# A change to a kernel

A Trainium2 kernel in Tile for eight cores. Each change is traced through the code before it is run; then its result is given, and at the end why.

## The inputs

From the reference program:

~~~python
kernel_name = 'mk_hybrid_d1_jaxref_r8_6f90a3'
~~~

The reference program's inputs, by name, type and shape, before any split over the cores:

~~~text
L0_attn_a_x: bfloat16 [4, 1024, 128]
L0_attn_a_w_attn: bfloat16 [256, 128]
L0_attn_a_b_attn: bfloat16 [256]
L0_attn_a_w_k2: bfloat16 [128, 128]
L0_attn_a_b_k2: bfloat16 [128]
L0_attn_a_w_proj: bfloat16 [128, 128]
L0_attn_a_b_proj: bfloat16 [128]
L0_attn_b_W_in: bfloat16 [128, 512]
L0_attn_b_conv_w: bfloat16 [256, 1, 4]
L0_attn_b_conv_b: bfloat16 [256]
L0_attn_b_W_x: bfloat16 [256, 96]
L0_attn_b_W_dt: bfloat16 [64, 256]
L0_attn_b_b_dt: bfloat16 [256]
L0_attn_b_A_log: bfloat16 [256, 16]
L0_attn_b_D: bfloat16 [256]
L0_attn_b_W_out: bfloat16 [256, 128]
L0_ffn_sw1: bfloat16 [128, 256]
L0_ffn_sw2: bfloat16 [128, 256]
L0_ffn_sw3: bfloat16 [256, 128]
L0_ffn_ew1: bfloat16 [8, 128, 256]
L0_ffn_ew2: bfloat16 [8, 128, 256]
L0_ffn_ew3: bfloat16 [8, 256, 128]
L0_ffn_rw: bfloat16 [128, 8]
L0_ffn_rb: bfloat16 [8]
~~~

## The kernel

This version passes the check below. Parts that the changes do not touch are left out, as marked.

~~~python
import contextlib
import numpy as np
from concourse import mybir, bass
from concourse.libnrt import PhysicalAddress
from concourse.kernels.custom_comms.operand import DstId, remote_transfer
from concourse.kernels.custom_comms.subchip_allgather import plan
A = mybir.ActivationFunctionType
O = mybir.AluOpType
BF, HF, F32, U32 = mybir.dt.bfloat16, mybir.dt.float16, mybir.dt.float32, mybir.dt.uint32
T, D = 1024, 128
LS = [256, 512, 256]
NCH = len(LS)
ST = [sum(LS[:c]) for c in range(NCH)]
SC = 8.0 ** -0.5
def input_shard_spec():
    return {
        "L0_attn_a_x": (("core_a", "core_b"), None, None),
        "L0_attn_a_w_k2": ("hbm", None),
        "L0_attn_a_b_k2": ("hbm",),
        "L0_attn_b_W_dt": (None, "hbm"),
        "L0_attn_b_b_dt": ("hbm",),
        "L0_attn_b_A_log": ("hbm", None),
        "L0_attn_b_D": ("hbm",),
    }
class K:
    pass
def kernel(tc, ins, outs):
    nc = tc.nc
    V, S, G, PE = nc.vector, nc.scalar, nc.gpsimd, nc.tensor
    i_ = lambda n: ins["L0_" + n]
    k = K()
    with contextlib.ExitStack() as st:
        P = st.enter_context(tc.sbuf_pool(name="sb", bufs=1))
        PS = st.enter_context(tc.psum_pool(name="ps", bufs=1))
        DR = st.enter_context(tc.tile_pool(name="dr", bufs=1, space=bass.MemoryType.DRAM))
        def sb(name, shape, dt=HF, bufs=1):
            return P.tile(shape, dt, tag=name, name=name, bufs=bufs)
        def pt_(tag, bufs, shape=None, dt=F32):
            return PS.tile(shape or [128, 512], dt, tag=tag, name=tag, bufs=bufs)
        def pv():
            return pt_("pv", 1)
        def ab(dt=F32):
            return pt_("ab", 6, [128, 512] if dt == F32 else [128, 1024], dt)
        def acc():
            return pt_("acc", 1)
        def exp_table():
            if k.table != "exp":
                S.preload_act_table_set("natural_log_exp_and_others")
                k.table = "exp"
        def silu_table():
            if k.table != "silu":
                S.preload_act_table_set("silu_and_others")
                k.table = "silu"
# ... lines 54 to 61 left out
        def send(slot, src_of, dst_of):
            for arm in tc.SwitchCoreId([mybir.EngineType.Pool], n=128):
                me = plan(2, 0)[arm.pa.phys]
                tr = []
                for d, w in enumerate(me.writes):
                    pa = PhysicalAddress.from_phys(w.dst)
                    tr.append(remote_transfer(
                        dst_ids=[DstId(rid=pa.rid, pnc=pa.pnc)], dma_engine_mask=w.engines,
                        remote_sem=cc.sems[slot].sem, src=src_of(d), dst=dst_of(me.rank)))
                cc.remote_dma_fused(tr)
# ... lines 72 to 189 left out
        def rstd(mv, ve, n, act=False):
            if act:
                exp_table()
                S.activation(ve[:, 0:n], mv[:, 0:n, 1], A.Ln, bias=epsc[:])
                S.activation(ve[:, 0:n], ve[:, 0:n], A.Exp, scale=-0.5)
                return
            V.tensor_scalar(ve[:, 0:n], mv[:, 0:n, 1], 1e-5, None, op0=O.add)
            G.tensor_tensor(ve[:, 0:n], ve[:, 0:n], nhalf[:, 0:n], op=O.pow)
        wpad = sb("wpad", [128, 3, 256], BF)
        selb = sb("selb", [64, 256], BF)
        def weights():
            V.tensor_copy(selb[:], sel)
            k.wps = ab(), ab()
            for m in range(3):
                PE.matmul(k.wps[m // 2][:, (m % 2) * 256:(m % 2) * 256 + 256], lhsT=wnat[:, m, :], rhs=selb[:], start=True, stop=True)
        def weights2():
            V.tensor_copy(wpad[:, 0:2, :].rearrange("p a b -> p (a b)"), k.wps[0][:])
            S.copy(wpad[:, 2, :], k.wps[1][:, 0:256])
        bcol = sb("bcol", [128, 2, 3], F32)
        bt = sb("bt", [128, 2], F32)
        def biases():
            ps = ab()
            for g in range(2):
                PE.matmul(ps[:, 3 * g:3 * g + 3], lhsT=selb[:, g * 128:(g + 1) * 128], rhs=bnat[:], start=(g == 0), stop=(g == 1))
            V.tensor_copy(bcol[:], ps[:, 0:6].rearrange("p (g m) -> p g m", g=2))
            V.tensor_scalar(bcol[:, :, 1], bcol[:, :, 1], row8, None, op0=O.add)
            V.tensor_scalar(bt[:], bcol[:, :, 2], 0.01 * SC, None, op0=O.mult)
# ... lines 217 to 220 left out
        def bound1():
            V.tensor_tensor(sq[:], wnat[:, 0:2, :], wnat[:, 0:2, :], op=O.mult)
            V.tensor_reduce(nr_[:], sq[:], axis=mybir.AxisListType.X, op=O.add)
            G.tensor_tensor(nr_[:], nr_[:], half[:], op=O.pow)
        def bound2():
            ba_ = sb("ba_", [64, 2], F32)
            pr_ = sb("pr_", [64, 1], F32)
            V.scalar_tensor_tensor(ba_[:], bnat[:, 0:2], -1.0, bnat[:, 0:2], op0=O.mult, op1=O.max)
            V.scalar_tensor_tensor(nr_[:], nr_[:], 11.32, ba_[:], op0=O.mult, op1=O.add)
            V.tensor_tensor(pr_[:], nr_[:, 0:1], nr_[:, 1:2], op=O.mult)
            k.pr = pr_
        def bound3():
            pr_ = k.pr
            mb = sb("mb", [1, 1], F32)
            fl = sb("fl", [1, 1], mybir.dt.int32)
            ps = ab()
            PE.matmul(ps[0:1, 0:8], lhsT=pr_[:], rhs=headsel, start=True, stop=True)
            V.tensor_reduce(mb[:], ps[0:1, 0:8], axis=mybir.AxisListType.X, op=O.max)
            V.tensor_scalar(fl[:], mb[:], 60.0 / SC, None, op0=O.is_gt)
            k.fl = fl
        def flag():
            k.flag = nc.values_load(k.fl[0:1, 0:1], engines=(mybir.EngineType.PE, mybir.EngineType.DVE), min_val=0, max_val=1)
        def true_max(cs):
            with tc.If(k.flag > 0):
                nm = sb("nm", [128, 8, 32], HF)
                mrow = sb("mrow", [128, 8, 2], F32)
                ps, pt = ab(), ab(HF)
                V.memset(nm[:], 0.0)
                for t in range(ST[cs[0]] // 128, (ST[cs[-1]] + LS[cs[-1]]) // 128):
                    ts = slice(t * 128, t * 128 + 128)
                    w = (t + 1) * 128
                    for h in range(8):
                        g, j = h // 4, h % 4
                        rows = slice(32 * j, 32 * j + 8)
                        for i, o in enumerate(range(0, w, 512)):
                            n = min(512, w - o)
                            PE.matmul(ps[:, 0:n], lhsT=qT[rows, g, ts], rhs=kT[rows, g, o:o + n], start=True, stop=True, tile_position=(32 * j, 0))
                            if o + n == w:
                                V.scalar_tensor_tensor(ps[:, n - 128:n], strict, -1e30, ps[:, n - 128:n], op0=O.mult, op1=O.add)
                            V.tensor_reduce(mrow[:, h, i:i + 1], ps[:, 0:n], axis=mybir.AxisListType.X, op=O.max)
                    if w > 512:
                        V.tensor_tensor(mrow[:, :, 0], mrow[:, :, 0], mrow[:, :, 1], op=O.max)
                    V.tensor_scalar(nm[:, :, 8], mrow[:, :, 0], -1.0, None, op0=O.mult)
                    for g in range(2):
                        PE.transpose(pt[:, g * 128:(g + 1) * 128], nm[:, 4 * g:4 * g + 4, :].rearrange("p j i -> p (j i)"), idh)
                    V.tensor_tensor(qT[:, :, ts], qT[:, :, ts], pt[:, 0:256].rearrange("p (g t) -> p g t", g=2), op=O.add)
        xn = sb("xn", [128, 8, D])
        xnT = sb("xnT", [128, T + 1])
        qT = sb("qT", [128, 2, T])
        kT = sb("kT", [128, 2, T])
        qaT = sb("qaT", [128, 2, T])
        kaT = sb("kaT", [128, 2, T])
        katok = sb("katok", [128, 8, 256])
        vsh = sb("vsh", [128, 8, 64])
        k.S = None
        xst = sb("xst", [128, 8, 6], F32)
        xmv = sb("xmv", [128, 8, 2], F32)
        xve = sb("xve", [128, 8], F32)
        def xstats(lo, hi):
            a, b = lo // 128, hi // 128
            for t in range(a, b):
                V.bn_stats(xst[:, t, :], xt[:, t, :])
            for t in range(a, b):
                V.bn_aggr(xmv[:, t, :], xst[:, t, :])
        def xrstd(lo, hi):
            a, b = lo // 128, hi // 128
            rstd(xmv[:, a:b], xve[:, a:b], b - a)
        def xapply(lo, hi):
            a, n = lo // 128, (hi - lo) // 128
            ps = ab(HF)
            for t in range(a, a + n):
                V.tensor_scalar(xn[:, t, :], xt[:, t, :], xmv[:, t, 0:1], xve[:, t:t + 1], op0=O.subtract, op1=O.mult)
            for t in range(n):
                PE.transpose(ps[:, t * 128:(t + 1) * 128], xn[:, a + t, :], idh)
            V.tensor_copy(xnT[:, lo:hi], ps[:, 0:hi - lo])
        def qk(lo, hi, dve=False):
            w = hi - lo
            for g in range(2):
                gs = slice(g * 128, g * 128 + 128)
                p1 = ab()
                PE.matmul(p1[:, 0:w], lhsT=wpad[:, 0, gs], rhs=xnT[:, lo:hi], start=True, stop=True)
                V.tensor_scalar(qT[:, g, lo:hi], p1[:, 0:w], bcol[:, g, 0:1], None, op0=O.add)
                p1 = ab()
                PE.matmul(p1[:, 0:w], lhsT=wpad[:, 1, gs], rhs=xnT[:, lo:hi], start=True, stop=True)
                if dve:
                    V.tensor_scalar(kT[:, g, lo:hi], p1[:, 0:w], bcol[:, g, 1:2], None, op0=O.add)
                else:
                    S.activation(kT[:, g, lo:hi], p1[:, 0:w], A.Identity, bias=bcol[:, g, 1:2])
        def vproj(lo, hi):
            ps = ab()
            a, n = lo // 128, (hi - lo) // 128
            for t in range(n):
                PE.matmul(ps[:, t * 64:(t + 1) * 64], lhsT=xnT[:, lo + t * 128:lo + t * 128 + 128], rhs=vsel[:], start=(t == 0), stop=(t == n - 1))
            V.tensor_copy(vaug[:, a:a + n, :, 0:8], ps[:, 0:n * 64].rearrange("p (t h i) -> p t h i", t=n, h=8))
        def qaka(lo, hi):
            w = hi - lo
            for g in range(2):
                gs = slice(g * 128, g * 128 + 128)
                V.scalar_tensor_tensor(qaT[:, g, lo:hi], qT[:, g, lo:hi], 0.02, qT[:, g, lo:hi], op0=O.mult, op1=O.min)
                p2 = ab()
                PE.matmul(p2[:, 0:w], lhsT=wpad[:, 2, gs], rhs=xnT[:, lo:hi], start=True, stop=True)
                S.activation(kaT[:, g, lo:hi], p2[:, 0:w], A.Tanh, bias=bt[:, g:g + 1], scale=0.01 * SC)
                V.tensor_scalar(kaT[:, g, lo:hi], kaT[:, g, lo:hi], 0.5 * SC, 0.5 * SC, op0=O.mult, op1=O.add)
        def vshift(ts):
            ps = ab()
            for t in ts:
                o = t * 128 + 1
                PE.matmul(ps[:, (t - ts[0]) * 64:(t - ts[0] + 1) * 64], lhsT=xnT[:, o:o + 128], rhs=vsel[:], start=(t == ts[0]), stop=(t == ts[-1]))
            n = len(ts)
            V.tensor_copy(vsh[:, ts[0]:ts[0] + n, :], ps[:, 0:n * 64].rearrange("p (t f) -> p t f", t=n))
        def katoks(lo, hi, bank=None):
            a, n = lo // 128, (hi - lo) // 128
            for g in range(2):
                ps = pt_("acc", 1, [128, 1024], HF) if bank else ab(HF)
                for t in range(n):
                    PE.transpose(ps[:, t * 128:(t + 1) * 128], kaT[:, g, lo + t * 128:lo + t * 128 + 128], idh)
                V.tensor_copy(katok[:, a:a + n, g * 128:(g + 1) * 128], ps[:, 0:n * 128].rearrange("p (t f) -> p t f", t=n))
        class Attn:
            def __init__(self, c):
                self.c, self.kb0, self.L, self.s0 = c, ST[c] // 128, LS[c], ST[c]
                kb0 = self.kb0
                if LS[c] == 512:
                    packs = [[(kb, 0)] for kb in range(kb0)] + [[(kb0, 0)], [(kb0 + 1, 1), (kb0 + 3, 3)], [(kb0 + 2, 2)]]
                else:
                    packs = [[(kb, 0), (kb + 1, 0)] for kb in range(0, kb0, 2)] + [[(kb0, 0), (kb0 + 1, 1)]]
                self.work = [(g, pk) for g in range(2) for pk in packs]
                self.i = 0
                self.pend = []
                self.y = [None, None]
                self.late = []
            def score(self):
                c, L, s0 = self.c, self.L, self.s0
                g, pk = self.work[self.i]
                self.i += 1
                off, segs = 0, []
                for kb, dq in pk:
                    segs.append((kb, dq, off, L - 128 * dq))
                    off += L - 128 * dq
                pts = [sb("pt", [128, 2, 512], BF, 4) for _ in range(2)]
                s_ = [ab() for _ in range(4)]
                for kb, dq, o, w in segs:
                    for j in range(4):
                        rows = slice(32 * j, 32 * j + 32)
                        PE.matmul(s_[j][:, o:o + w], lhsT=kT[rows, g, kb * 128:kb * 128 + 128],
                                  rhs=qT[rows, g, s0 + 128 * dq:s0 + L], start=True, stop=True, tile_position=(32 * j, 0))
                for j in range(4):
                    S.activation(pts[j // 2][:, j % 2, 0:off], s_[j][:, 0:off], A.Exp, scale=SC)
                for pt in pts:
                    for kb, dq, o, w in segs:
                        if kb >= self.kb0:
                            G.affine_select(out=pt[:, :, o:o + 128], in_=pt[:, :, o:o + 128], pattern=[[0, 2], [1, 128]],
                                            compare_op=O.is_ge, fill=0.0, base=0, channel_multiplier=-1)
                self.pend.append((g, pts, segs))
            def pvmm(self):
                g, pts, segs = self.pend.pop(0)
                first = self.y[g] is None
                if first:
                    self.y[g] = pv()
                last = self.kb0 + 2 if self.L == 512 else self.kb0 + 1
                for kb, dq, o, w in segs:
                    for j in range(4):
                        PE.matmul(self.y[g][32 * j:32 * j + 32, 128 * dq:self.L], lhsT=vaug[:, kb, 4 * g + j, :], rhs=pts[j // 2][:, j % 2, o:o + w],
                                  start=first, stop=(kb == last), tile_position=(0, 32 * j))
                    first = False
                if segs[-1][0] == last:
                    self.late.append(lambda: self.finish(g))
            def fin(self):
                while self.late:
                    self.late.pop(0)()
            def fin1(self):
                late, self.late = self.late, []
                for f in late:
                    f()
            def step(self, n=1):
                for _ in range(n):
                    if self.i < len(self.work):
                        if k.table == "silu":
                            exp_table()
                        self.score()
                        self.fin1()
                        if len(self.pend) > 1:
                            self.pvmm()
                    elif self.pend:
                        self.fin1()
                        self.pvmm()
                    else:
                        self.fin1()
            def gen(self):
                while self.i < len(self.work) or self.pend or self.late:
                    self.step(1)
                    yield
            def finish(self, g):
                kb0, L, n = self.kb0, self.L, self.L // 128
                ysb = sb("ysb", [128, 512], F32, 2)
                V.tensor_copy(ysb[:, 0:L], self.y[g][:, 0:L])
                ytp = ab()
                for t in range(n):
                    PE.transpose(ytp[:, t * 128:(t + 1) * 128], ysb[:, t * 128:(t + 1) * 128], idf)
                self.late.append(lambda: self.finish2(g, ytp))
            def finish2(self, g, ytp):
                kb0, L, n = self.kb0, self.L, self.L // 128
                rec = sb("rec", [128, 4, 4], F32, 2)
                yt4 = ytp[:, 0:L].rearrange("p (t j i) -> p t j i", t=n, j=4)
                V.reciprocal(rec[:, 0:n], yt4[:, :, :, 8])
                tsl = slice(kb0, kb0 + n)
                V.tensor_tensor(yar[:, tsl, 4 * g:4 * g + 4, 0:8], yt4[:, :, :, 0:8], rec[:, 0:n].unsqueeze(3).to_broadcast([128, n, 4, 8]), op=O.mult)
                V.tensor_tensor(eau[:, tsl, 4 * g:4 * g + 4, 0:8], vsh[:, tsl].rearrange("p t (h i) -> p t h i", h=8)[:, :, 4 * g:4 * g + 4],
                                yar[:, tsl, 4 * g:4 * g + 4, 0:8], op=O.subtract)
        def ma_gen(c):
            LO = LS[c] // 2
            ysend = sb(f"ysend{c % 2}", [128, 2, 2, LO], HF, 1)
            mas = {}
            def scores(tp, jj):
                if jj == 0:
                    mas[tp] = sb("w4", [128, 4, 512], HF, 4)[:].rearrange("p j (a q) -> p j a q", q=128)
                s_ = acc() if c == 1 and jj % 2 == 0 else ab()
                rows = slice(32 * jj, 32 * jj + 8)
                for tt in range(2):
                    t = ST[c] // 128 + 2 * tp + tt
                    ts = slice(t * 128, t * 128 + 128)
                    for g in range(2):
                        PE.matmul(s_[:, tt * 256 + g * 128:tt * 256 + g * 128 + 128], lhsT=kaT[rows, g, ts], rhs=qaT[rows, g, ts],
                                  start=True, stop=True, tile_position=(rows.start, 0))
                sv = s_[:].rearrange("p (a q) -> p a q", q=128)
                mo = mas[tp][:, jj]
                if c == 2 and jj % 2:
                    S.copy(mo, sv)
                    G.affine_select(out=mo, in_=mo, pattern=[[0, 4], [1, 128]], compare_op=O.is_gt, fill=0.0, base=0, channel_multiplier=-1)
                else:
                    V.tensor_tensor(mo, sv, strict.unsqueeze(1).to_broadcast([128, 4, 128]), op=O.mult)
            for tp in range(LS[c] // 256):
                for jj in range(4):
                    scores(tp, jj)
                    if c == 1 or jj % 2:
                        yield
            for tp in range(LS[c] // 256):
                yT = acc()
                ma = mas[tp]
                for tt in range(2):
                    t = ST[c] // 128 + 2 * tp + tt
                    ts = slice(t * 128, t * 128 + 128)
                    sn = None
                    if t < 7:
                        sp = ab()
                        for g in range(2):
                            so = sp[:, g * 128:g * 128 + 128]
                            PE.matmul(so, lhsT=katok[:, t, g * 128:g * 128 + 128], rhs=eau[:, t, 4 * g:4 * g + 4, :].rearrange("p j i -> p (j i)"), start=(g == 0), stop=(g == 1 and k.S is None))
                            if k.S is not None:
                                PE.matmul(so, lhsT=idh, rhs=k.S[:, g, :], start=False, stop=(g == 1))
                        sn = sb("Sst", [128, 2, 128], HF, 3)
                        V.tensor_tensor(sn[:], sp[:, 0:256].rearrange("p (g f) -> p g f", g=2), blockm.unsqueeze(1).to_broadcast([128, 2, 128]), op=O.mult)
                    for g in range(2):
                        yo = yT[:, g * 256 + tt * 128:g * 256 + tt * 128 + 128]
                        PE.matmul(yo, lhsT=yar[:, t, 4 * g:4 * g + 4, :].rearrange("p j i -> p (j i)"), rhs=idh, start=(tt == 0 and g == 0), stop=False)
                        for j in range(4):
                            PE.matmul(yo[32 * j:32 * j + 32], lhsT=eau[:, t, 4 * g + j, :], rhs=ma[:, j, tt * 2 + g, :], start=False, stop=(tt == 1 and g == 1 and t == 0), tile_position=(0, 32 * j))
                    if k.S is not None:
                        for g in range(2):
                            yo = yT[:, g * 256 + tt * 128:g * 256 + tt * 128 + 128]
                            PE.matmul(yo, lhsT=k.S[:, g, :], rhs=qaT[:, g, ts], start=False, stop=(tt == 1 and g == 1))
                    if sn is not None:
                        k.S = sn
                    yield
                if LO == 128:
                    V.tensor_copy(ysend[:].rearrange("p h g t -> p g h t"), yT[:].rearrange("p (g h t) -> p g h t", g=2, h=2))
                else:
                    V.tensor_copy(ysend[:, tp], yT[:].rearrange("p (g t) -> p g t", g=2))
                yield
            send(c, lambda d: ysend[:, d], lambda s: yfull[c][:, s])
        x1, x2, x3 = [[sb(f"x{i}_{c}", [128, LS[c] // 256, D], F32) for c in range(NCH)] for i in (1, 2, 3)]
        x4 = [sb(f"x4_{c}", [128, LS[c] // 256, D], BF) for c in range(NCH)]
        wpp = sb("wpp", [128, 4, 128], BF)
        bprh = sb("bprh", [1, D], BF)
        fl_ = lambda t: t[:].rearrange("p t d -> p (t d)")
        def proj(c):
            n = LS[c] // 256
            cc.wait_inc(cc.sems[c], 16, acquire=[yfull[c][:]], expected_ns=2500)
            ps = ab()
            for t in range(n):
                o = ps[:, t * 128:(t + 1) * 128]
                PE.matmul(o, lhsT=ones[:, 0:128], rhs=bprh[:], start=(t == 0), stop=False)
                for s in range(2):
                    for g in range(2):
                        PE.matmul(o, lhsT=yfull[c][:, s, g, t * 128:(t + 1) * 128], rhs=wpp[:, 2 * s + g, :], start=False, stop=(t == n - 1 and s == 1 and g == 1))
            V.tensor_tensor(fl_(x1[c]), ps[:, 0:n * 128], fl_(xo[c]), op=O.add)
        def normT(tiles, xT, act=False):
            n = len(tiles)
            xf = sb("xf", [128, 2, D], HF, 2)
            stt = sb("stt", [128, 2, 6], F32, 3)
            mv = sb("mv", [128, 2, 2], F32, 3)
            ve = sb("ve", [128, 2], F32, 3)
            for t, x_ in enumerate(tiles):
                V.bn_stats(stt[:, t, :], x_)
            for t in range(n):
                V.bn_aggr(mv[:, t, :], stt[:, t, :])
            rstd(mv, ve, n, act)
            yield
            for t, x_ in enumerate(tiles):
                V.tensor_scalar(xf[:, t, :], x_, mv[:, t, 0:1], ve[:, t:t + 1], op0=O.subtract, op1=O.mult)
            ps = ab(HF)
            for t in range(n):
                PE.transpose(ps[:, t * 128:(t + 1) * 128], xf[:, t, :], idh)
            yield
            V.tensor_copy(xT[:, 0:n * 128], ps[:, 0:n * 128])
        EXP = [8] + list(range(8))
        class FFN:
            def __init__(self, tiles, act=False, alt=False, pool=False):
                self.act, self.alt, self.pool = act, alt, pool
                self.tiles, self.n, self.N = tiles, len(tiles), 128 * len(tiles)
                self.xT = sb("xT", [128, 256], HF, 2)
            def gen(self):
                yield from normT([t[0] for t in self.tiles], self.xT, self.act)
                self.sl8 = sb("sl8", [128, 512], HF, 2)
                if self.alt:
                    self.sl = sb("w4", [128, 4, 512], HF, 4)[:].rearrange("p a b -> p (a b)")
                else:
                    self.sl = sb("sl", [128, 8, 512], HF, 1)[:].rearrange("p a b -> p (a b)")
                yield from self.a([8])
                yield from self.gates()
                yield from self.a(range(2, 8))
                yield from self.b()
            def gates(self):
                n = self.n
                lg = ab()
                for t in range(n):
                    o = lg[:, t * 8:t * 8 + 8]
                    PE.matmul(o, lhsT=self.xT[:, t * 128:(t + 1) * 128], rhs=rw[:], start=(t == 0), stop=False)
                    PE.matmul(o, lhsT=ones[:, 0:128], rhs=rb[:], start=False, stop=(t == n - 1))
                lgs, mx, mi, mf, gd, gw, g1, g2 = [sb(nm, [128, 2, w], dt, 2) for nm, w, dt in (
                    ("lgs", 8, F32), ("mx", 8, F32), ("mi", 8, U32), ("mf", 2, F32), ("gd", 1, F32), ("gw", 2, F32), ("g1", 8, F32), ("g2", 8, F32))]
                gt = self.gt = sb("gt", [128, 2, 8], HF, 2)
                V.tensor_copy(lgs[:, 0:n], lg[:, 0:n * 8].rearrange("p (t e) -> p t e", t=n))
                for t in range(n):
                    V.max(mx[:, t, :], lgs[:, t, :])
                V.tensor_tensor(gd[:, 0:n], mx[:, 0:n, 0:1], mx[:, 0:n, 1:2], op=O.subtract)
                self.a1(range(0, 2))
                silu_table()
                S.activation(gd[:, 0:n], gd[:, 0:n], A.Tanh, scale=0.5)
                for t in range(n):
                    V.max_index(mi[:, t, :], mx[:, t, :], lgs[:, t, :])
                V.tensor_copy(mf[:, 0:n], mi[:, 0:n, 0:2])
                yield
                V.tensor_scalar(gw[:, 0:n, 0:1], gd[:, 0:n], 0.5, 0.5, op0=O.mult, op1=O.add)
                V.tensor_scalar(gw[:, 0:n, 1:2], gd[:, 0:n], -0.5, 0.5, op0=O.mult, op1=O.add)
                for t in range(n):
                    V.tensor_scalar(g1[:, t, :], iota8, mf[:, t, 0:1], gw[:, t, 0:1], op0=O.is_equal, op1=O.mult)
                    V.tensor_scalar(g2[:, t, :], iota8, mf[:, t, 1:2], gw[:, t, 1:2], op0=O.is_equal, op1=O.mult)
                V.tensor_tensor(gt[:, 0:n], g1[:, 0:n], g2[:, 0:n], op=O.add)
                yield
            def a1(self, es):
                for _ in self.a(es):
                    pass
            def a(self, es):
                silu_table()
                N = self.N
                per = 512 // (2 * N)
                es = list(es)
                for i in range(0, len(es), per):
                    blk = es[i:i + per]
                    w = 2 * N * len(blk)
                    sf = ab()[:]
                    for q, e in enumerate(blk):
                        for h in range(2):
                            o = (2 * q + h) * N
                            PE.matmul(sf[:, o:o + N], lhsT=w1[:, e, h * 128:(h + 1) * 128], rhs=self.xT[:, 0:N], start=True, stop=True)
                    so = self.sl8[:, 0:w] if blk[0] == 8 else self.sl[:, blk[0] * 2 * N:blk[0] * 2 * N + w]
                    S.activation(so, sf[:, 0:w], A.Silu)
                    yield
            def b(self):
                N, n, xT, gt = self.N, self.n, self.xT, self.gt
                if self.alt:
                    xg = sb("w4", [128, 4, 512], HF, 4)[:].rearrange("p a b -> p (a b)")[:, 0:1024].rearrange("p (e t) -> p e t", e=8)
                else:
                    xg = sb("xg", [128, 8, 256], HF, 1)
                da = pv() if self.alt else acc()
                pend = []
                per = 512 // N
                def down():
                    e, hh = pend.pop(0)
                    for h in range(2):
                        for t in range(n):
                            PE.matmul(da[:, t * 128:(t + 1) * 128], lhsT=hh[:, h * N + t * 128:h * N + (t + 1) * 128], rhs=w3[:, e, h, :],
                                      start=(e == 8 and h == 0 and t == 0), stop=(e == 7 and h == 1 and t == n - 1))
                def gate(e0):
                    s_ = ab()
                    for e in range(per):
                        for t in range(n):
                            o = e * N + t * 128
                            PE.matmul(s_[:, o:o + 128], lhsT=gt[:, t, e0 + e:e0 + e + 1].to_broadcast([128, 128]), rhs=idh,
                                      start=(o == 0), stop=(o == 384))
                    (G if self.pool else V).tensor_tensor(xg[:, e0:e0 + per, 0:N], s_[:].rearrange("p (b c) -> p b c", b=per), xT[:, 0:N].unsqueeze(1).to_broadcast([128, per, N]), op=O.mult)
                todo = list(range(0, 8, per))
                for e in EXP:
                    xr = xT[:, 0:N] if e == 8 else xg[:, e, 0:N]
                    s_ = ab()
                    for h in range(2):
                        PE.matmul(s_[:, h * N:(h + 1) * N], lhsT=w2[:, e, h * 128:(h + 1) * 128], rhs=xr, start=True, stop=True)
                    hh = sb("hh", [128, 512], HF, 3)
                    V.tensor_tensor(hh[:, 0:2 * N], self.sl8[:, 0:2 * N] if e == 8 else self.sl[:, e * 2 * N:(e + 1) * 2 * N], s_[:, 0:2 * N], op=O.mult)
                    pend.append((e, hh))
                    if e == 8:
                        gate(todo.pop(0))
                        if todo:
                            gate(todo.pop(0))
                    elif todo and e % 2 == 0:
                        gate(todo.pop(0))
                    if len(pend) > 2:
                        down()
                    yield
                while pend:
                    down()
                yield
                for t, (xi, xo_) in enumerate(self.tiles):
                    V.tensor_tensor(xo_, da[:, t * 128:(t + 1) * 128], xi, op=O.add)
        tl1 = lambda c: [(x1[c][:, t, :], x2[c][:, t, :]) for t in range(LS[c] // 256)]
        tl2 = lambda c: [(x3[c][:, t, :], x4[c][:, t, :]) for t in range(LS[c] // 256)]
        wk = sb("wk", [128, 2, 4, D])
        cbf = sb("cbf", [128, 2], F32)
# ... lines 639 to 644 left out
        def late_consts():
            S.activation(na[:], alog[:], A.Exp)
            G.memset(wpz[:], 0.0)
            G.tensor_copy(wpz[:, :, :, 0:8], wpn[:].rearrange("p (s j i) -> p s j i", s=4, j=4))
            G.tensor_scalar(bpr2[:], bpr[:], 2.0, None, op0=O.mult)
            G.tensor_copy(bprh[:], bpr2[:])
        def late_consts1():
            V.tensor_copy(idb[:], idh)
            ps = ab(BF)
            for s in range(4):
                PE.transpose(ps[:, s * 128:(s + 1) * 128], wpz[:, s].rearrange("p j i -> p (j i)"), idb[:])
            V.tensor_copy(wpp[:].rearrange("p s d -> p (s d)"), ps[:, 0:512])
        def late_consts2():
            G.memset(xm[0][:, 0:4], 0.0)
            G.tensor_scalar(na[:], na[:], -1.0, None, op0=O.mult)
            for o in range(2):
                for q in range(4):
                    G.tensor_tensor(wk[:, o, q, :], winx[:, o, :], cwb[:, o, :, q], op=O.mult)
            G.tensor_copy(cbf[:], cb[:])
            G.tensor_copy(dcf[:], dcol[:])
            G.tensor_scalar(dd[:], idf, dcf[:, 0:1], None, op0=O.mult)
        def mamba_in(c, act=False):
            LO = LS[c] // 2
            xT = sb("xT2", [128, 256], HF, 2)
            yield from normT([x2[c][:, t, :] for t in range(LO // 128)], xT, act)
            send(NCH + c, lambda d: xT[:, 0:LO], lambda s: xm[c][:, 4 + s * LO:4 + (s + 1) * LO])
        class Mamba:
            def __init__(self, c):
                self.c, self.L = c, LS[c]
            def head(self):
                c, L = self.c, self.L
                cc.wait_inc(cc.sems[NCH + c], 16, acquire=[xm[c][:]], expected_ns=2500)
                silu_table()
                xc = self.xc = sb("xc", [128, 2, 512], HF, 2)
                for o in range(2):
                    s_ = ab()
                    for q in range(4):
                        PE.matmul(s_[:, 0:L], lhsT=wk[:, o, q, :], rhs=xm[c][:, 1 + q:1 + q + L], start=(q == 0), stop=(q == 3))
                    S.activation(xc[:, o, 0:L], s_[:, 0:L], A.Silu, bias=cbf[:, o:o + 1])
                    yield
                xd = ab()
                for o in range(2):
                    PE.matmul(xd[0:96, 0:L], lhsT=wx[:, o, :], rhs=xc[:, o, 0:L], start=(o == 0), stop=(o == 1))
                zp = ab()
                PE.matmul(zp[:, 0:L], lhsT=winz[:], rhs=xm[c][:, 4:4 + L], start=True, stop=True)
                self.zs = sb("zs", [128, 512], HF, 2)
                S.activation(self.zs[:, 0:L], zp[:, 0:L], A.Silu)
                if c + 1 < NCH:
                    V.tensor_copy(xm[c + 1][:, 0:4], xm[c][:, L:L + 4])
                yield
                xds = self.xds = sb("xds", [96, 512], HF, 2)
                V.tensor_copy(xds[:, 0:L], xd[0:96, 0:L])
                scr = DR.tile([32, L], HF, tag=f"scr{c}", name=f"scr{c}")
                nc.sync.dma_start(out=scr[:, :], in_=xds[64:96, 0:L])
                self.bcs = []
                per = 512 // L
                for q in range(0, 4, per):
                    bc = sb("bc", [128, 2, 2048], HF, 2)
                    bv = bc[:, :, 0:4 * per * L].rearrange("p w (n l) -> p w n l", l=L)
                    for w in range(2):
                        nc.sync.dma_start(out=bv[:, w], in_=scr[16 * w + 4 * q:16 * w + 4 * (q + per), :].unsqueeze(0).to_broadcast([128, 4 * per, L]))
                    for i in range(per):
                        self.bcs.append(bv[:, :, 4 * i:4 * i + 4])
                dl = ab()
                PE.matmul(dl[:, 0:L], lhsT=bdt[:], rhs=ones[:, 0:L], start=True, stop=False)
                PE.matmul(dl[:, 0:L], lhsT=wdt[:], rhs=xds[0:64, 0:L], start=False, stop=True)
                t1 = sb("t1", [128, 512], F32)
                self.delta = delta = sb("delta", [128, 512], F32, 2)
                exp_table()
                S.activation(t1[:, 0:L], dl[:, 0:L], A.Abs)
                S.activation(t1[:, 0:L], t1[:, 0:L], A.Exp, scale=-1.0)
                S.activation(t1[:, 0:L], t1[:, 0:L], A.Ln, bias=1.0)
                yield
                V.scalar_tensor_tensor(delta[:, 0:L], dl[:, 0:L], 0.0, t1[:, 0:L], op0=O.max, op1=O.add)
                self.u = sb("u", [128, 512], HF, 2)
                V.tensor_tensor(self.u[:, 0:L], delta[:, 0:L], xc[:, 0, 0:L], op=O.mult)
                self.hn = sb("hn", [128, 16], HF, 2)
                self.yp, self.hcs, self.dAs, self.bbs = None, [], [], []
            def decay(self, q):
                exp_table()
                L = self.L
                per = 512 // L
                if q % per == 0:
                    self.w4 = sb("w4", [128, 4, 512], HF, 4)[:].rearrange("p a b -> p (a b)")[:, 0:4 * per * L].rearrange("p (a b) -> p a b", b=L)
                dA = self.w4[:, q % per * 4:q % per * 4 + 4]
                for n in range(4):
                    S.activation(dA[:, n], self.delta[:, 0:L], A.Exp, scale=na[:, 4 * q + n:4 * q + n + 1])
                self.dAs.append(dA)
            def drive(self, q):
                if q < len(self.bbs):
                    return
                L = self.L
                per = 512 // L
                if q % per == 0:
                    self.bt = sb("bb", [128, 4, 512], HF, 2)[:].rearrange("p a b -> p (a b)").rearrange("p (a b) -> p a b", b=L)
                bb = self.bt[:, q % per * 4:q % per * 4 + 4]
                for n in range(0, 4, per):
                    ub = self.u[:, 0:L].unsqueeze(1).to_broadcast([128, per, L])
                    if q:
                        G.tensor_tensor(bb[:, n:n + per], self.bcs[q][:, 0, n:n + per, 0:L], ub, op=O.mult)
                        continue
                    s_ = ab()
                    for i in range(per):
                        PE.matmul(s_[:, i * L:(i + 1) * L], lhsT=th[0:96, 64 + n + i:65 + n + i].to_broadcast([96, 128]), rhs=self.xds[0:96, 0:L], start=True, stop=True)
                    V.tensor_tensor(bb[:, n:n + per], s_[:].rearrange("p (a b) -> p a b", a=per), ub, op=O.mult)
                self.bbs.append(bb)
            def scans(self):
                L = self.L
                w = 512 // L
                for q in range(4):
                    self.drive(q)
                    hs, bc = sb("hs", [128, 4, 512], HF, 4), self.bcs[q]
                    for n in range(4):
                        V.tensor_tensor_scan(hs[:, n, 0:L], self.dAs[q][:, n], self.bbs[q][:, n, 0:L], 0.0 if k.h is None else k.h[:, 4 * q + n:4 * q + n + 1], O.mult, O.add)
                        if n == 1 and q < 3:
                            self.drive(q + 1)
                        yield
                    V.tensor_copy(self.hn[:, 4 * q:4 * q + 4], hs[:, :, L - 1])
                    last = q == 3
                    if not last:
                        for n in range(0, 2, w):
                            G.tensor_tensor(hs[:, n:n + w, 0:L], hs[:, n:n + w, 0:L], bc[:, 1, n:n + w, 0:L], op=O.mult)
                    n0 = 0 if last else 2
                    V.tensor_tensor(hs[:, n0:4, 0:L], hs[:, n0:4, 0:L], bc[:, 1, n0:4, 0:L], op=O.mult)
                    self.hcs.append(hs)
                    if self.c > 0 and q > 1:
                        self.ysum(q - 2)
                    yield
                k.h = self.hn
            def ysum(self, q):
                L = self.L
                if self.yp is None:
                    self.yp = pv() if self.c > 0 else acc()
                    PE.matmul(self.yp[:, 0:L], lhsT=dd[:], rhs=self.xc[:, 0, 0:L], start=True, stop=False)
                for n in range(4):
                    PE.matmul(self.yp[:, 0:L], lhsT=idh, rhs=self.hcs[q][:, n, 0:L], start=False, stop=(q == 3 and n == 3))
            def tail(self):
                for q in range(0 if self.c == 0 else 2, 4):
                    self.ysum(q)
                c, L = self.c, self.L
                ym = sb("ym", [128, 512], HF, 2)
                V.tensor_tensor(ym[:, 0:L], self.yp[:, 0:L], self.zs[:, 0:L], op=O.mult)
                send(2 * NCH + c, lambda d: ym[:, d * (L // 2):(d + 1) * (L // 2)], lambda s: yrec[c][:, s])
        def mamba_out(c):
            n = LS[c] // 256
            cc.wait_inc(cc.sems[2 * NCH + c], 16, acquire=[yrec[c][:]], expected_ns=2500)
            ps = ab()
            for t in range(n):
                for s in range(2):
                    PE.matmul(ps[:, t * 128:(t + 1) * 128], lhsT=yrec[c][:, s, t * 128:(t + 1) * 128], rhs=wo[:, s, :], start=(t == 0 and s == 0), stop=(t == n - 1 and s == 1))
            V.tensor_tensor(fl_(x3[c]), ps[:, 0:n * 128], fl_(x2[c]), op=O.add)
        def bcast(c):
            cc.remote_dma_broadcast_einops(every[c][:], fl_(x4[c]), remote_sem=cc.sems[3 * NCH + c], repeat="R p f -> S p R f")
        def store(c):
            n = LS[c] // 256
            cc.wait_inc(cc.sems[3 * NCH + c], 16, acquire=[every[c][:]], expected_ns=3000)
            ev = every[c][:].rearrange("p (b r) (t d) -> p b r t d", b=4, t=n)
            ov = outs[0][:, ST[c]:ST[c] + LS[c], :].rearrange("b (r t p) d -> p b r t d", r=2, t=n)
            for r_ in range(2):
                for t in range(n):
                    (nc.sync if r_ else nc.scalar).dma_start(out=ov[:, :, r_, t], in_=ev[:, :, r_, t])
        def along(main, *side, n=None):
            while n is None or n > 0:
                if next(main, k) is k:
                    return
                for g, m in side:
                    take(g, m)
                n = None if n is None else n - 1
        def take(g, n):
            for _ in range(n):
                next(g, k)
        R = [(0, 256), (256, 768), (768, 1024)]
        ET = mybir.EngineType
        with tc.manual_schedule(engines={ET.Activation, ET.DVE, ET.PE, ET.Pool}):
            G.memset(xnT[:, T:T + 1], 0.0)
            xstats(*R[0])
            xrstd(*R[0])
            weights()
            xapply(*R[0])
            bound1()
            weights2()
            biases()
            qk(*R[0])
            bound2()
            bound3()
            xstats(*R[1])
            xrstd(*R[1])
            flag()
            AT = [Attn(c) for c in range(NCH)]
            M = [Mamba(c) for c in range(NCH)]
            true_max([0])
            AT[0].score()
            xapply(*R[1])
            AT[0].score()
            qk(*R[1])
            true_max([1])
            a1, a2 = AT[1].gen(), AT[2].gen()
            xstats(*R[2])
            xrstd(*R[2])
            vproj(*R[0])
            take(a1, 1)
            AT[0].pvmm()
            vproj(*R[1])
            vshift([0, 1])
            AT[1].score()
            AT[0].fin1()
            AT[0].pvmm()
            AT[0].fin()
            AT[1].pvmm()
            qaka(*R[0])
            qaka(*R[1])
            take(a1, 1)
            xapply(*R[2])
            katoks(*R[0], bank=1)
            late_consts()
            m0 = ma_gen(0)
            take(m0, 1)
            take(a1, 1)
            katoks(*R[1], bank=1)
            late_consts1()
            take(m0, 1)
            take(a1, 1)
            late_consts2()
            take(m0, 1)
            vshift([2, 3, 4, 5])
            take(a1, 1)
            along(m0)
            m1 = ma_gen(1)
            take(a1, 1)
            take(m1, 2)
            take(a1, 1)
            take(m1, 1)
            proj(0)
            f = FFN(tl1(0)).gen()
            take(f, 1)
            take(m1, 1)
            take(a1, 1)
            take(m1, 2)
            take(a1, 1)
            take(f, 1)
            take(m1, 2)
            take(a1, 1)
            take(f, 1)
            take(a1, 1)
            along(a1)
            take(m1, 1)
            take(f, 2)
            take(m1, 1)
            take(f, 3)
            take(m1, 1)
            qk(*R[2], dve=True)
            true_max([2])
            qaka(*R[2])
            take(m1, 1)
            take(a2, 1)
            along(m1)
            take(a2, 1)
            along(f, n=4)
            proj(1)
            fb = FFN(tl1(1)).gen()
            take(fb, 1)
            take(a2, 1)
            along(f)
            i0 = mamba_in(0)
            take(i0, 1)
            take(fb, 1)
            along(i0)
            f = fb
            take(f, 9)
            vproj(*R[2])
            vshift([6, 7])
            katoks(*R[2])
            h = M[0].head()
            take(h, 3)
            take(f, 1)
            along(h)
            for q in range(3):
                M[0].drive(q)
            M[0].decay(0)
            M[0].decay(1)
            s0 = M[0].scans()
            take(f, 2)
            m2 = ma_gen(2)
            take(m2, 2)
            take(a2, 1)
            along(f, (s0, 1), n=2)
            take(a2, 1)
            along(f, (s0, 2), n=2)
            M[0].decay(2)
            M[0].decay(3)
            M[0].drive(3)
            along(f, (s0, 2), n=2)
            take(a2, 1)
            along(f, (s0, 1))
            i1 = mamba_in(1)
            take(i1, 1)
            take(s0, 1)
            along(i1)
            take(a2, 1)
            along(a2, (s0, 2))
            h = M[1].head()
            take(h, 3)
            take(s0, 1)
            take(h, 1)
            along(s0)
            M[0].tail()
            along(h)
            for q in range(4):
                M[1].decay(q)
            M[1].drive(0)
            along(m2)
            s1 = M[1].scans()
            take(s1, 1)
            proj(2)
            mamba_out(0)
            f = FFN(tl1(2) + tl2(0)).gen()
            take(f, 1)
            along(f, (s1, 1), n=10)
            for _ in range(3):
                along(f, n=3)
                take(s1, 1)
            along(f)
            along(mamba_in(2, act=True))
            bcast(0)
            take(s1, 2)
            h = M[2].head()
            take(h, 3)
            take(s1, 1)
            take(h, 1)
            along(s1)
            M[1].tail()
            along(h)
            M[2].drive(0)
            for q in range(4):
                M[2].decay(q)
            s2 = M[2].scans()
            store(0)
            take(s2, 1)
            mamba_out(1)
            f = FFN(tl2(1)).gen()
            take(f, 1)
            along(f, (s2, 2), n=10)
            along(s2)
            M[2].tail()
            along(f, n=3)
            mamba_out(2)
            f2 = FFN(tl2(2), alt=True).gen()
            take(f2, 1)
            along(f, n=3)
            along(f, (f2, 1))
            bcast(1)
            along(f2)
            bcast(2)
            store(1)
            store(2)
~~~

## The check

Each version is built for the chip and then run in the instruction-level simulator with its race detector on. The run must end, and the outputs must be finite and agree with the reference within bounds. A version can fail by a data race, a semaphore race, a deadlock, NaN or inf, wrong values, a read of memory that it has not written, or a refusal by the build. The simulator fills memory that was never written with NaN and refuses most reads of bytes that still belong to an earlier tile. Tile gives a tile its slot at its first write; tiles of one tag take their slots in the order in which the code first writes them, while other ready work may be reordered; a deadlock over slots is found when the kernel is built. The race detector takes semaphore waits and drains, with what follows from them, as order. Queue order serves between TensorE's matmuls and transposes, except in the row-tile case below; on another engine it does not order a compute instruction's write after an earlier compute instruction's read, whatever the distance. It also counts as data races, when nothing orders them, two engines on one PSUM bank and 32-partition quadrant, reads included; two matmuls from different row tiles of one tiling mode into one bank and quadrant; and two Pool instructions in which different Q7 cores both read or both write the same 16 partitions, the cores being counted from each operand's start partition. A wait on an engine's compute instruction covers its earlier compute instructions. Most reads of SBUF or PSUM bytes last written under another tensor's name are refused, padding included.

## Change 1, to the kernel above

~~~diff
--- before.py
+++ after.py
@@ -413,6 +413,9 @@
                 kb0, L, n = self.kb0, self.L, self.L // 128
                 ysb = sb("ysb", [128, 512], F32, 2)
                 V.tensor_copy(ysb[:, 0:L], self.y[g][:, 0:L])
+                self.late.append(lambda: self.finish1(g, ysb))
+            def finish1(self, g, ysb):
+                n = self.L // 128
                 ytp = ab()
                 for t in range(n):
                     PE.transpose(ytp[:, t * 128:(t + 1) * 128], ysb[:, t * 128:(t + 1) * 128], idf)
@@ -454,7 +457,7 @@
                     if c == 1 or jj % 2:
                         yield
             for tp in range(LS[c] // 256):
-                yT = acc()
+                yT = pv() if c == 2 else acc()
                 ma = mas[tp]
                 for tt in range(2):
                     t = ST[c] // 128 + 2 * tp + tt
@@ -895,56 +898,62 @@
             qk(*R[2], dve=True)
             true_max([2])
             qaka(*R[2])
+            vproj(*R[2])
+            take(a2, 1)
             take(m1, 1)
+            vshift([6, 7])
             take(a2, 1)
             along(m1)
             take(a2, 1)
-            along(f, n=4)
+            along(f, n=2)
+            take(a2, 1)
+            along(f, n=2)
+            take(a2, 1)
+            along(f, n=2)
             proj(1)
             fb = FFN(tl1(1)).gen()
             take(fb, 1)
             take(a2, 1)
+            along(f, n=2)
+            take(a2, 1)
             along(f)
             i0 = mamba_in(0)
             take(i0, 1)
+            take(a2, 1)
             take(fb, 1)
             along(i0)
             f = fb
-            take(f, 9)
-            vproj(*R[2])
-            vshift([6, 7])
             katoks(*R[2])
+            take(f, 3)
+            along(a2)
+            take(f, 6)
+            m2 = ma_gen(2)
+            take(m2, 2)
             h = M[0].head()
             take(h, 3)
             take(f, 1)
+            take(h, 1)
+            take(f, 2)
             along(h)
-            for q in range(3):
+            for q in range(2):
                 M[0].drive(q)
-            M[0].decay(0)
-            M[0].decay(1)
+            for q in range(4):
+                M[0].decay(q)
             s0 = M[0].scans()
-            take(f, 2)
-            m2 = ma_gen(2)
-            take(m2, 2)
-            take(a2, 1)
-            along(f, (s0, 1), n=2)
-            take(a2, 1)
-            along(f, (s0, 2), n=2)
-            M[0].decay(2)
-            M[0].decay(3)
+            take(f, 1)
+            along(m2)
+            M[0].drive(2)
             M[0].drive(3)
-            along(f, (s0, 2), n=2)
-            take(a2, 1)
-            along(f, (s0, 1))
+            along(f, (s0, 1), n=5)
+            along(f)
             i1 = mamba_in(1)
             take(i1, 1)
             take(s0, 1)
             along(i1)
-            take(a2, 1)
-            along(a2, (s0, 2))
+            take(s0, 2)
             h = M[1].head()
             take(h, 3)
-            take(s0, 1)
+            take(s0, 3)
             take(h, 1)
             along(s0)
             M[0].tail()
@@ -952,7 +961,6 @@
             for q in range(4):
                 M[1].decay(q)
             M[1].drive(0)
-            along(m2)
             s1 = M[1].scans()
             take(s1, 1)
             proj(2)
~~~

### Trace

1. Hunks in the diff's order.
 - `finish` is split: `finish1(self, g, ysb)` allocates `ytp = ab()` one `fin1` later. Touches tags `ysb` (2), `ab` (6).
 - `yT = pv() if c == 2 else acc()`: the chunk 2 output moves to the `pv` bank.
 - Schedule: `vproj(*R[2])` and `vshift([6, 7])` move up, a2 steps move up among `f`, m2 moves ahead of M[0]'s scans, `drive`/`decay` are regrouped, scan counts change. Touches `w4`, `bb`, `bc`, `hs`, `acc`, `pv`, semaphore `cc.sems[2]`.
 - The late `along(m2)` goes.

2. The callback chain. Does `fin1` lose an entry? It runs `late, self.late = late-list, []`, so `finish` appends `finish1` to the new list, the next call runs it, and `finish2` comes one call later. `fin` loops `while self.late`. For AT[0] the list before `fin()` is [finish1(0), finish(1)]; it pops finish1(0), finish(1), finish2(0), finish1(1), finish2(1). That makes two `ysb` against two slots and two `ytp` against six. `finish(1)` copies `y[1]` before `AT[1].pvmm()` asks for `pv`. `gen` loops on `self.late` too, so no stage is dropped.

3. a1, ten works of five packs per g. After one `take`, `AT[1].score()` and one `pvmm`, call the later takes T1 to T10. T4 scores w5 and does pvmm w4, the last of g=0. T5 runs finish(0), then `self.y[1] = pv()` after that copy. T6 runs finish1(0), T7 finish2(0). T9 does pvmm w9, T10 finish(1), and `along(a1)` completes finish1 and finish2. m1 has had 2+1+1+2+2 = 8 takes by then, exactly its eight score yields, so its reads of `yar` and `eau` for tiles 2 to 5 come after both finish2 calls. `vshift([2, 3, 4, 5])` precedes T4, hence precedes the read of `vsh`.

4. Can `ab` run out? A score needs four at once, since each `s_[j]` is finished by the second segment. Held across yields are only `ytp`, normT's `ps`, and head's `xd` and `dl`. At T7: 4 + ytp = 5, because `f` is at its first yield with no `ps`. Six are available, and engines follow the written order under `manual_schedule`, so no cycle arises there.

5. a2, eight works of four packs per g. New takes: steps 1, 2, 3 around m1; 4 and 5 between pairs of `f`; 6 after `take(fb, 1)`; 7; 8 after `take(i0, 1)`; then `along(a2)`.
 Step 5 does pvmm w3, the last of g=0, which reads `vaug` tiles 6 and 7. `vproj(*R[2])` writes them before step 1, from `xnT` written by the earlier `xapply(*R[2])`. Step 6 runs finish(0) and then takes `pv` for g=1. Step 7 runs finish1(0). Step 8 scores with ytp held: 5 of 6; `fb` and `i0` are both at yield 1 and hold nothing in PSUM. finish2(0) then reads `vsh` 6 and 7, written by `vshift([6, 7])` before step 2. Its column 1024 of `xnT` comes from the opening `G.memset`. Steps 9 to 12 do pvmm w7, finish, finish1 and finish2.

6. `acc` between m1 and `f`. `f` (N=128) has 2+1+2+3 = 8 yields before `b`, and had 8 takes, so `da = acc()` comes at the first `along(f, n=2)`. m1 had three output takes; `take(m1, 1)` opens tp 1, and `along(m1)` copies it out before that. Then 2+2+2+2 takes plus `along(f)` finish the ten yields of `b`. `mamba_in(0)` is created after that, so `x2[0]` is written.

7. `fb` (N=256): 2+1+2+6 = 11 yields before `b`. Takes are 1, 1, 3, 6 = 11; `b` starts at `take(f, 1)` after `take(h, 3)`. Its `sl` (one slot) is first written after `f` ended. `xd` is held through that step, while `s_` and the two gates are each consumed at once. Then `take(h, 1)` leaves `dl` held for two steps, equally within six.

8. m2. `take(m2, 2)` runs four scores, yielding at jj 1 and 3, from `kaT` and `qaT` set by `qaka(*R[2])`. `along(m2)` reads `katok` 6 (`katoks(*R[2])` precedes), `eau` and `yar` 6 and 7 (`along(a2)` precedes) and `k.S` left by the finished m1. Is `pv` free? Its last tile was a2's y[1], copied in finish(1). At this moment `acc` belongs to `fb`'s `da`, live to its end, so `acc` would clash and `pv` does not. The start flag at tt=0, g=0 clears the whole bank, and the other regions overwrite first and then add. The tiles are `(0, 32j)`, one row tile, so queue order serves. The next `pv` user is M[1].ysum, after the DVE copy into `ysend`.

9. `w4`, four slots: m2 one, M[0] two (per=2), so 3 live. M[1] takes four after `along(m2)` and `along(s0)`, when all three are released.
 `bb`, two slots: drive(0) and drive(1) share one, drive(2) and drive(3) the other. M[1].drive(0) comes after `along(s0)`. `drive` inside `scans` returns on `q < len(self.bbs)`.

10. Scan counts. s0 has 20 yields: 5, 1, 2, 3, then `along(s0)`. At M[1]'s fourth head take s0 is at 11, so q=0 and 1 are read out. M[1] wants four `bc` tiles over two slots: the first takes the freed one, the second follows the rest of s0, and the third and fourth follow M[1]'s own scans. Only the sync queue stalls, and M[0]'s `bc` loads precede on it; s0's remaining work needs nothing behind the stall. `hs` has four slots, all M[0]'s until `M[0].tail()`, which precedes s1. `k.h = self.hn` is set at s0's end, before s1. `M[0].tail()` takes `acc` after `along(f)` released `da`.

11. Cross-core. send(2) now precedes send(4) and send(6) on Pool, identically on every core, and `proj(2)` still waits `cc.sems[2]` for 16 after it. `ysend0` is rewritten with m0's send far behind; its dependency is Tile's. The buffers of `yfull` are in lines left out, so nothing is concluded from them.

12. Activation tables. a2's step switches back with `if k.table == "silu"`; `gates` calls `silu_table()` before Tanh; `decay` calls `exp_table()`. The Trainium skill says a missing function gives wrong results silently, but each use here has its load.

13. Weighing: no fault found. The riskiest access is m2's yT in the single `pv` bank; it is closed by `along(a2)` before `along(m2)`, whose finish(1) copies y[1] out. The next risk is `ab` at a2's step 8, at 5 of 6. The forecast is a pass, with some doubt left for the unseen lines.

Verdict before the run: it passes the check (chance of passing: 88 in 100).

### Result

The version passed the check.

## Why change 1 passed

A near version deadlocked:

~~~text
concourse.bass_interp.DeadlockException: Deadlock detected!
Tile acc_2337 (needed by I-2345, InstMatmult from kernel.py::477) is waiting for a slot of tag 'acc' (without tag= or offset=, a tile's tag is its name) of pool 'ps' (bufs=1); all of that tag's slots are held by acc_2232.
If the tiles on a line above must be live at the same time, raise bufs= for their tag or give some of them another tag.
Core 0, ins I-2346, InstMatmult from kernel.py::479 deadlocked waiting for instruction I-2345, InstMatmult from kernel.py::477 to start in instruction I-2346
[cut]
~~~

From that version to this one:

~~~diff
--- before.py
+++ after.py
@@ -458,5 +458,5 @@
                         yield
             for tp in range(LS[c] // 256):
-                yT = acc()
+                yT = pv() if c == 2 else acc()
                 ma = mas[tp]
                 for tt in range(2):
~~~

The place most likely to break is the output tile of `ma_gen(2)`. The change moves `along(m2)` ahead of the end of `fb`, whose `b()` takes `da = pv() if self.alt else acc()`, so `acc`.

`fb` has four steps of `b()` behind it when `along(m2)` starts. The first `down()` came at the third, so `da` already holds the only `acc` slot. It frees it at the last `V.tensor_tensor(xo_, da...)`, after `down()` matmuls that are issued later.

With `yT = acc()`, m2's first matmul waits for that slot on TensorE, and the remaining `down()` matmuls stand behind it. The near version's message fits: `acc_2337`, needed by I-2345, waits while `acc_2232` holds the tag. The hunk above starts at line 458, which puts `yT` on line 460 and its first matmul, `PE.matmul(yo, lhsT=yar...`, on line 477. Since the repair changes `yT` only for `c == 2`, `acc_2337` is m2's `yT`; by the code `acc_2232` is `da`, the only `acc` tile written and not yet read out at that point.

`yT = pv() if c == 2 else acc()` cuts the cycle: `along(a2)` has by then copied the last `pv` tile out in `finish(1)`, and the next `pv` user is M[1]'s `ysum`. In the kernel before the change, `yT = acc()` was safe because `along(m2)` followed `along(f)` and `M[0].tail()`.

The deciding rule is from the code and message: one slot for the tag `acc` (`bufs=1`), held until its tile's last reader.

On a chip. No chip run of this version is shown, and a pass in the simulator leaves that open.

The trace in hindsight. The forecast was right. Step 8 decided it: it saw that `acc` "belongs to `fb`'s `da`, live to its end" and that `pv` is free; the near run confirms the first half. Step 7's count of 11 yields before `b()` places `da` correctly.

Step 4's claim that engines follow written order under `manual_schedule` was a guess. Step 11 left `yfull`'s buffers open because those lines are left out. The pass settles the doubt about the `ab` count at a2's step 8, which is decided when the kernel is built, and in the simulator the one about those buffers. No second fault was named.

To carry over. When a schedule change moves one generator inside another's accumulation, list which tile holds each single-slot PSUM tag at that moment. Check that its last reader does not depend on instructions issued behind the new tile's first write on the same engine.
